# A change to a kernel

A Trainium2 kernel in raw Bass. Each change is traced through the code before it is run; then its result is given, and at the end why.

## The inputs

The reference program's inputs, by name, type and shape:

~~~text
x: float32 [32, 256, 256]
ctx_1024: float32 [32, 77, 256]
g_xattn: float32 [2]
g_ffn: float32 [2]
L0_xattn_Wq: float32 [256, 256]
L0_xattn_bq: float32 [256]
L0_xattn_Wkv: float32 [512, 256]
L0_xattn_bkv: float32 [512]
L0_xattn_Wo: float32 [256, 256]
L0_xattn_bo: float32 [256]
L0_ffn_w_freq_real: float32 [256, 256]
L0_ffn_w_freq_imag: float32 [256, 256]
L0_ffn_bias: float32 [256]
L1_xattn_wq: float32 [256, 256]
L1_xattn_wk: float32 [256, 256]
L1_xattn_wv: float32 [256, 256]
L1_xattn_wo: float32 [256, 256]
L1_xattn_rel_bias: float32 [32, 16]
L1_ffn_gate_w: float32 [8, 256]
L1_ffn_w_up: float32 [8, 512, 256]
L1_ffn_w_down: float32 [8, 256, 512]
L1_ffn_expert_bias: float32 [8]
~~~

## The kernel

This version passes the check below. Parts that the changes do not touch are left out, as marked.

~~~python
import math
from contextlib import ExitStack, contextmanager
import numpy as np
import concourse.bass as bass
from concourse import mybir
F32, F32R, BF16 = mybir.dt.float32, mybir.dt.float32r, mybir.dt.bfloat16
U32, I32 = mybir.dt.uint32, mybir.dt.int32
ALU, ACT, AX = mybir.AluOpType, mybir.ActivationFunctionType, mybir.AxisListType
P = 128
B, T, D = 32, 256, 256
S = 77
H, DH = 16, 16
G, HG = 2, 8
NC, NK = T // P, D // P
S0, S1 = 64, S - 64
NJ = HG // 2
MAIN, REST = HG * S0, HG * S1
KEYS = MAIN + REST
VW = DH + 1
GV = HG * VW
E, HID = 8, 512
# ... lines 22 to 31 stand in the diff
TURNS = ("t0", "a0", "t1", "t2", "a1", "t3")
def buckets(distance):
    nb, most = 16, 128
    rp = np.abs(distance)
    exact = nb // 2
    ratio = np.log(np.maximum(rp, 1).astype(np.float32) / np.float32(exact))
    large = exact + (ratio / np.float32(math.log(most / exact)) * np.float32(nb - exact)).astype(np.int32)
    return (distance > 0) * nb + np.where(rp < exact, rp, np.minimum(large, nb - 1))
def constants():
    p = np.arange(P)
    ident = np.eye(P)
    head_of_dim = p[:, None] // DH == np.arange(HG)
    head_of_rest = p[:, None] // S1 == np.arange(HG)
# ... lines 45 to 48 left out
    before = p[:, None] < p[None, :]
    k = np.arange(LINE)
    hot = np.zeros((32, LINE))
    hot[buckets(S - 1 - k), k] = 1
    a = 2 * np.pi * (np.outer(np.arange(D), np.arange(D)) % D) / D
    f = np.float32
    return {
        "c_ident": ident.astype(f), "c_head_of_dim": head_of_dim.astype(f), "c_head_of_rest": head_of_rest.astype(f),
        "c_expand": expand.astype(f), "c_before": before.astype(f), "c_hot": hot.astype(f),
        "c_cos": np.cos(a).astype(f), "c_sin": np.sin(a).astype(f),
    }
WQ0, WK0, WO0, WQ1, WK1, WO1, WF, WV0, WV1 = range(9)
# ... lines 61 to 67 stand in the diff
    part2 = ExitStack()
    def sbuf(ctx, name, shape, dt=F32):
        return ctx.enter_context(nc.sbuf_tensor(name, shape, dt))
    with keep:
        sems = {}
        def sem(name):
            if name not in sems:
                sems[name] = keep.enter_context(nc.semaphore(name))
            return sems[name]
        bank = [keep.enter_context(nc.psum_tensor(f"bank{i}", [P, 512], F32)) for i in range(5, 8)]
        sc = keep.enter_context(nc.psum_tensor("scores", [P, 5, 512], F32))
        bankA, bankB, bankC = bank
        ident = sbuf(keep, "ident", [P, P])
        run = sbuf(keep, "run", [P, E])
        token_id = sbuf(keep, "token_id", [P, NC])
        gates = sbuf(keep, "gates", [P, 4])
        first_row = sbuf(keep, "first_row", [P, E])
        tile_table = sbuf(keep, "tile_table", [1, 2 * NT], I32)
        sb1 = lambda name, shape, dt=F32: sbuf(part1, name, shape, dt)
# ... lines 87 to 142 left out
        score = sb1("score", [P, NC, E])
        biased = sb1("biased", [P, NC, E])
        top = sb1("top", [P, NC, E])
        top_i = sb1("top_i", [P, NC, E], U32)
        top_f = sb1("top_f", [P, NC, 2])
        hot = sb1("hot", [P, 2, NC, E])
        hot_s = sb1("hot_s", [P, 2, NC, E])
        weight = [sb1(f"weight{u}", [P, 2, NC]) for u in range(2)]
        hot_sum = sb1("hot_sum", [P, NC, E], BF16)
        place_e = sb1("place_e", [P, NC, E])
        hot_p = sb1("hot_p", [P, 2, NC, E])
        place_f = sb1("place_f", [P, 2, NC])
# ... lines 155 to 162 stand in the diff
        tiles_f = sb1("tiles_f", [P, E])
        until = sb1("until", [P, E])
        shift = sb1("shift", [P, E])
# ... lines 166 to 172 stand in the diff
        fft_in = pr[0][:].rearrange("p g j t -> p (g j t)").rearrange("p (n k d) -> p n k d", n=4, k=NK)
        w_raw = {w: pr[1][:].rearrange("p g j t -> p (g j t)").rearrange("p (n k d) -> p n k d", n=4, k=NK)[:, n]
                 for n, w in enumerate((WQ0, WK0, WO0, WV0))}
        w_raw |= {w: t[:] for w, t in ((WQ1, x[0]), (WK1, x[1]), (WO1, xn[0]), (WV1, xn[1]))}
        WEIGHTS = ((WQ0, "wq0_t"), (WK0, "wk0_t"), (WO0, "wo0_t"), (WV0, "wv0_t"),
                   (WQ1, "L1_xattn_wq"), (WK1, "L1_xattn_wk"), (WO1, "L1_xattn_wo"), (WV1, "L1_xattn_wv"))
        rflat = [r[:].rearrange("p j c d -> p (j c d)") for r in routed]
        fft_neg, fft_ut = (rflat[0][:, n * 512:(n + 1) * 512].rearrange("p (k d) -> p k d", k=NK) for n in range(2))
        fft_vt, wf_full = (rflat[1][:, n * 512:(n + 1) * 512].rearrange("p (k d) -> p k d", k=NK) for n in range(2))
        before_f = x_end[:, 0, 0:P]
        bias_f = pr[0][:].rearrange("p g j t -> p (g j) t")
        bias_rest_f = pr_rest[0][:]
# ... lines 185 to 190 left out
        bank_ht = (sc[:, 4], bankC[:])
        SMALL = 16 * 16
        TABLES = 16 * (2 + HG + 4 * NC)
        LINKS = 52
        TOKEN_BANKS = ((0, 0), (0, 1), (G, 0), (1, 0), (1, 1))
        def view(t, offset, dims, part0=0, parts=P):
            row = t[:].ap[0][0]
            return bass.AP(t, part0 * row + offset, [[row, parts], *dims])
        sb2 = lambda name, shape, dt=F32: sbuf(part2, name, shape, dt)
        part1.close()
        up_hi = sb2("up_hi", [P, E, NK * HID], F32R)
        up_lo = sb2("up_lo", [P, E, NK * HID], F32R)
# ... lines 203 to 209 stand in the diff
        relu = [sb2(f"relu{i}", [P, HID]) for i in range(2)]
        h = [sb2(f"h{i}", [P, HID]) for i in range(2)]
        ht_hi = [sb2(f"ht_hi{i}", [P, NH, P], F32R) for i in range(2)]
        ht_lo = [sb2(f"ht_lo{i}", [P, NH, P], F32R) for i in range(2)]
        y = [sb2(f"y{i}", [P, D]) for i in range(DEEP)]
        def passes(hi_a, lo_a, hi_b, lo_b):
            return ((hi_a, hi_b), (lo_a, hi_b), (hi_a, lo_b))
        def cols(t, l, u, g, tile):
            return t[:, l, u, g, tile * P:tile * P + (P if tile < NJ else REST)]
        def carrier(engine):
            engine.sem_inc(sem("carried"), 1)
        def num(t, per, more):
# ... lines 222 to 282 left out
        def part1_order(do, fori):
# ... lines 284 to 287 left out
            def first_half(t, before, after):
                half(do, (0, t, 0), True, steps(before, {5: [("values", 1, t)], 7: [("values_rest", 1, t)]}, spread_steps(0, 1, t), start_steps(1, t), after))
# ... lines 290 to 320 left out
            with fori(0, PAIRS - 1) as it:
# ... lines 322 to 340 left out
                do[stage](1, t)
        def in_order(fori, up, x_turn, down, h_turn):
            def step(k, j, end=None):
                if end is None or j + 1 < end:
                    up(k, j + 1)
                if end is None or j + 2 < end:
                    x_turn(k, j + 2)
                h_turn(k, j)
                if j > 0:
                    down(k, j - 1)
            x_turn(0, 0)
            up(0, 0)
# ... lines 353 to 362 stand in the diff
        block = keep.enter_context(nc.Block())
        @block.sync
        def _(sp):
            small = [
                (ident[:], a["c_ident"]), (head_of_dim[:], a["c_head_of_dim"]), (head_of_rest[:], a["c_head_of_rest"]),
                (before_f[:], a["c_before"]), (table[:], a["L1_xattn_rel_bias"]),
                (bq[:], a["L0_xattn_bq"].rearrange("(g p) -> p g", p=P)),
                (bk[:, 0, :], a["L0_xattn_bkv"][0:D].rearrange("(g p) -> p g", p=P)),
                (bv_row[:], a["L0_xattn_bkv"][D:2 * D].partition_broadcast(P)),
                (bo_row[:], a["L0_xattn_bo"].partition_broadcast(P)),
                (ffn_row[:], a["L0_ffn_bias"].partition_broadcast(P)),
                (eb_row[:], a["L1_ffn_expert_bias"].partition_broadcast(P)),
# ... lines 375 to 391 left out
            sp.wait_ge(sem("fft_done"), 1)
            sp.wait_ge(sem("w_split"), 2)
            line = bias_line.tensor
            for e in range(2):
                sp.dma_start(bias_f[e * S0:(e + 1) * S0],
                             bass.AP(line, e * LINE, [[1, S0], [2 * LINE, G * NJ], [1, T]])).then_inc(sem("tab_in"), 16)
            for hh in range(HG):
                sp.dma_start(bias_rest_f[hh * S1:(hh + 1) * S1],
                             bass.AP(line, hh * LINE + S0, [[1, S1], [HG * LINE, G], [1, T]])).then_inc(sem("tab_in"), 16)
            for c in range(NC):
                for g in range(G):
                    start = g * HG * LINE + c * P
# ... lines 404 to 410 stand in the diff
                for u in range(2):
                    wait(sp, f"c_hi_ready{u}", num(t, 1, 0))
                    wait(sp, f"c_lo_ready{u}", num(t, 1, 0))
                    sp.dma_start(ctx[u][:], a["ctx_t"][bass.ds(num(t, 2, u), 1), :, :]
                                 .rearrange("b (k p) s -> p (b k) s", p=P)).then_inc(sem(f"ctx_in{u}"), 16)
            def load_x(u, t):
                wait(sp, f"x_added{u}", num(t, 3, 0))
                sp.dma_start(x[u][:], a["x_rows"][bass.ds(num(t, 2 * T, u * T), T), :]
                             .rearrange("(c p) d -> p c d", p=P)).then_inc(sem(f"x_in{u}"), 16)
            def store_x(u, t):
                sp.wait_ge(sem(f"x_added{u}"), num(t, 3, 3))
                sp.dma_start(acc[bass.ds(num(t, 2 * T, u * T), T), :].rearrange("(c p) d -> p c d", p=P), x_end[:])\
                  .then_inc(sem(f"x_out{u}"), 16)
            part1_order({"loads": loads, "load_x": load_x, "store_x": store_x}, sp.Fori)
            sp.wait_ge(sem("ranks_done1"), PAIRS)
            sp.wait_ge(sem("id_next"), 2 * PAIRS)
            sp.wait_ge(sem("place_ready1"), PAIRS)
            for u in range(2):
                sp.wait_ge(sem(f"routed_ready{u}"), PAIRS)
# ... lines 430 to 436 stand in the diff
                    sp.wait_ge(sem("part_lo"), n - 3)
# ... lines 438 to 455 stand in the diff
            pool.memset(rows_each[:], float(T)).then_inc(sem("consts"), 1)
            pool.memset(bk[:, 1, :], 0.0).then_inc(sem("consts"), 1)
            pool.memset(ones_b[:], 1.0).then_inc(sem("consts"), 1)
            pool.iota(iota_e[:], pattern=[[1, E]], base=0, channel_multiplier=0,
                      allow_small_or_imprecise_dtypes=True).then_inc(sem("consts"), 1)
            pool.iota(first_row[:], pattern=[[CAP, E]], base=0, channel_multiplier=0,
                      allow_small_or_imprecise_dtypes=True).then_inc(sem("consts"), 1)
            pool.iota(run[:], pattern=[[CAP, E]], base=0, channel_multiplier=0,
                      allow_small_or_imprecise_dtypes=True).then_inc(sem("consts"), 1)
            pool.iota(token_id[:], pattern=[[P, NC]], base=0, channel_multiplier=1,
                      allow_small_or_imprecise_dtypes=True).then_inc(sem("consts"), 1)
# ... lines 467 to 474 stand in the diff
            pool.wait_ge(sem("line_done"), 1)
            pool.memset(vb[:], 0.0).then_inc(sem("vb_zero"), 1)
            pool.wait_ge(sem("vb_zero"), 1)
            for e in range(2):
                for l in range(2):
                    for u in range(2):
                        pool.memset(view(vb, (l * 2 + u) * G * NJ * GV + e * VW + DH,
                                         [[NJ * GV, G], [GV + 2 * VW, NJ], [1, 1]], e * S0, S0), 1.0).then_inc(sem("v_ones"), 1)
                pool.wait_ge(sem("v_ones"), 4 * (e + 1))
            pool.wait_ge(sem("small_in"), SMALL)
            for l in range(2):
                for u in range(2):
# ... lines 487 to 500 left out
            def norm(s, u, t):
                if s < 2:
                    pool.wait_ge(sem(f"xn_ready{u}"), num(t, 4, s + 1))
                    pool.tensor_tensor(x[u][:], x[u][:], (bo_row, ffn_row)[s][:, None, :].to_broadcast([P, NC, D]), ALU.add)\
                        .then_inc(sem(f"x_biased{u}"), 1)
            def spread(l, u, t, n):
# ... lines 507 to 513 left out
                pool.tensor_tensor(to[:, l, u, g, 0:MAIN].rearrange("p (h s) -> p h s", h=HG),
                                   k[:, l, g, u, None, 0:S0].to_broadcast([P, HG, S0]), mask.to_broadcast([P, HG, S0]), ALU.mult)
                pool.tensor_tensor(to[:, l, u, g, MAIN:KEYS].rearrange("p (h s) -> p h s", h=HG),
                                   k[:, l, g, u, None, S0:S].to_broadcast([P, HG, S1]), mask.to_broadcast([P, HG, S1]), ALU.mult)\
                    .then_inc(sem(f"kb_ready{l}{u}"), 1)
            def weights(u, t):
# ... lines 520 to 522 left out
                for j in range(2):
                    last = pool.tensor_tensor(hot_s[:, j], hot[:, j], score[:], ALU.mult)
                last.then_inc(sem(f"halved{u}"), 1)
                step = 1
                for width in (4, 2):
                    pool.wait_ge(sem(f"halved{u}"), num(t, 3, step))
                    pool.tensor_tensor(hot_s[:, :, :, 0:width], hot_s[:, :, :, 0:width], hot_s[:, :, :, width:2 * width], ALU.add)\
# ... lines 530 to 532 left out
                pool.tensor_tensor(weight[u][:], hot_s[:, :, :, 0], hot_s[:, :, :, 1], ALU.add).then_inc(sem(f"weight_ready{u}"), 1)
# ... lines 534 to 537 left out
                pool.tensor_tensor(token_id[:], token_id[:], rows_each[:], ALU.add).then_inc(sem("id_next"), 1)
            def send(u, t):
                pool.wait_ge(sem(f"place_ready{u}"), num(t, 1, 1))
                pool.wait_ge(sem(f"routed_ready{u}"), num(t, 1, 1))
                pool.wait_ge(sem(f"id_ready{u}"), num(t, 1, 1))
                carrier(pool)
                for j in range(2):
                    for c in range(NC):
                        pool.indirect_dma_start(
                            out=sorted_rows, out_offset=bass.IndirectOffsetOnAxis(ap=place[u][:, j, c:c + 1], axis=0),
                            in_=routed[u][:, j, c, :], in_offset=None).then_inc(sem(f"scattered{u}"), 16)
            pool.wait_ge(sem("consts"), 10)
            pool.wait_ge(sem("setup_vec"), 1)
            part1_order({
                "split_ctx": split_ctx, "stats0": lambda u, t: pow_var(0, u, t), "output": lambda l, u, t: pow_var(2 * l + 1, u, t),
                "ffn": lambda u, t: pow_var(2, u, t), "norm": norm, "spread": spread, "weights": weights, "send": send,
# ... lines 554 to 574 stand in the diff
            act.activation(gates[:], gates[:], ACT.Tanh).then_inc(sem("gates_ready"), 1)
            act.activation(expand[:], expand_raw, ACT.Copy).then_inc(sem("small_copied"), 1)
            act.activation(ident_r[:], ident[:], ACT.Copy).then_inc(sem("small_copied"), 1)
            act.activation(ident_b[:], ident[:], ACT.Copy).then_inc(sem("small_copied"), 1)
            act.activation(before_b[:], before_f[:], ACT.Copy).then_inc(sem("small_copied"), 1)
            act.activation(wg_hi[:], wg_raw[:], ACT.Copy).then_inc(sem("small_copied"), 1)
            act.wait_ge(sem("w_in"), 16 * len(WEIGHTS))
            act.wait_ge(sem("gates_ready"), 1)
            for w, _name in WEIGHTS:
                scale = gates[:, WO.index(w):WO.index(w) + 1] if w in WO else 1.0
                act.activation(w_hi[:, w], w_raw[w], ACT.Copy, scale=scale).then_inc(sem("w_hi_ready"), 1)
            act.wait_ge(sem("wf_sum"), 1)
# ... lines 587 to 618 left out
            def turn_max(u, t, l, g):
                act.wait_ge(sem(f"mt_done{u}"), num(t, 2 * G, l * G + g + 1))
                act.activation(neg_mx[u][:, g], sc[0:HG, G * g, 0:T], ACT.Copy, scale=-1.0).then_inc(sem(f"neg_mx_ready{u}"), 1)
            def exp(u, t, l, g):
# ... lines 623 to 626 left out
                if g < G:
                    act.activation(pr[u][:, g].rearrange("p j t -> p (j t)"), sc[:, 2 * g:2 * g + 2, :].rearrange("p b n -> p (b n)"),
                                   ACT.Exp, scale=scale).then_inc(sem(f"exp_done{u}"), 1)
                else:
                    act.activation(pr_rest[u][:].rearrange("p g t -> p (g t)"), sc[0:REST, 4, :], ACT.Exp, scale=scale)\
# ... lines 632 to 642 left out
                last.then_inc(sem(f"routed_ready{u}"), 1)
            part1_order({"split_ctx": split_ctx, "keys": keys, "turn": turn, "queries": queries, "turn_max": turn_max,
                         "exp": exp, "choose": choose, "weigh": weigh}, act.Fori)
            for n in range(2 * E):
                act.wait_ge(sem(f"raw_in{n % 4}"), 16 * (n // 4 + 1))
                act.activation((up_hi, down_hi)[n % 2][:, n // 2], raw[n % 4][:], ACT.Copy).then_inc(sem("part_hi"), 1)
            def xt_part(k, j):
                act.wait_ge(sem("xe_used"), k * DEEP + (j + 1))
                act.activation(xt_hi[j % 2][:].rearrange("p k t -> p (k t)"), sc[:, j % 2, 0:D], ACT.Copy).then_inc(sem("xt_hi_ready"), 1)
            def up_part(k, j):
                act.wait_ge(sem("up_done"), k * DEEP + (j + 1))
                act.activation(relu[j % 2][:], sc[:, 2 + j % 2, :], ACT.Relu).then_inc(sem("relu_ready"), 1)
# ... lines 655 to 661 stand in the diff
                act.activation(ht_hi[j % 2][:].rearrange("p k t -> p (k t)"), bank_ht[j % 2], ACT.Copy).then_inc(sem("ht_hi_ready"), 1)
            in_order(act.Fori, up_part, xt_part, down_part, ht_part)
        @block.vector
        def _(dve):
            links = [0]
            def link(ins, t=(0, 0)):
                links[0] += 1
                ins.then_inc(sem("dve_link"), 1)
                dve.wait_ge(sem("dve_link"), links[0] if isinstance(t[0], int) else t[0] * LINKS + links[0])
            dve.wait_ge(sem("fft_in"), 64)
            dve.tensor_scalar(fft_neg, fft_in[:, 3], -1.0, None, ALU.mult).then_inc(sem("fft_uv_out"), 1)
            dve.wait_ge(sem("fft_uv"), 1)
            dve.tensor_copy(fft_ut, sc[:, 0, :].rearrange("p (k n) -> p k n", k=NK)).then_inc(sem("fft_uv_out"), 1)
            dve.tensor_copy(fft_vt, sc[:, 1, :].rearrange("p (k n) -> p k n", k=NK)).then_inc(sem("fft_uv_out"), 1)
            dve.wait_ge(sem("line_done"), 1)
            dve.tensor_copy(line_sb, sc[0:H, 2, 0:LINE]).then_inc(sem("line_ready"), 1)
            dve.wait_ge(sem("gates_ready"), 1)
            link(dve.tensor_scalar(wf_gate[:], gates[:, 2:3], 1.0 / D, None, ALU.mult))
            link(dve.tensor_scalar(bo_row[:], bo_row[:], gates[:, 0:1], None, ALU.mult))
            link(dve.tensor_scalar(ffn_row[:], ffn_row[:], gates[:, 2:3], None, ALU.mult))
            dve.wait_ge(sem("w_in"), 16 * len(WEIGHTS))
            for n, (w, _name) in enumerate(WEIGHTS):
                dve.wait_ge(sem("w_hi_ready"), n + 1)
                scale = gates[:, WO.index(w):WO.index(w) + 1] if w in WO else 1.0
                last = dve.scalar_tensor_tensor(out=w_lo[:, w], in0=w_raw[w], scalar=scale, in1=w_hi[:, w],
                                                op0=ALU.mult, op1=ALU.subtract)
# ... lines 688 to 691 left out
            dve.tensor_scalar(wf_full, sc[:, 4, :].rearrange("p (k n) -> p k n", k=NK), wf_gate[:, 0:1], None, ALU.mult)\
# ... lines 693 to 704 left out
            def keys(l, t):
                dve.wait_ge(sem(f"k_hi_ready{l}"), num(t, 1, 1))
                for g in range(G):
                    last = dve.scalar_tensor_tensor(
                        out=k_lo[:, l, g].rearrange("p u s -> p (u s)"), in0=(bankA, bankC)[l][:, g * 2 * SP:(g + 1) * 2 * SP],
                        scalar=bk[:, l, g:g + 1], in1=k_hi[:, l, g].rearrange("p u s -> p (u s)"), op0=ALU.add, op1=ALU.subtract)
                last.then_inc(sem(f"k_lo_ready{l}"), 1)
            def stats_of(s, u, t):
# ... lines 713 to 722 left out
                dve.tensor_scalar(var[u][:], mv[u][:, :, 1], EPS, None, ALU.add).then_inc(sem(f"var_ready{u}"), 1)
            def norm(s, u, t):
# ... lines 725 to 728 left out
                for c in range(NC):
                    last = dve.tensor_scalar(to[:, c], rows[:, c], mv[u][:, c, 0:1], rstd[u][:, c:c + 1], ALU.subtract, ALU.mult)
# ... lines 731 to 735 left out
            def add_x(s, u, t):
# ... lines 737 to 741 left out
                dve.tensor_tensor((x_end if s == 2 else x[u])[:].rearrange("p c d -> p (c d)"), x[u][:].rearrange("p c d -> p (c d)"),
                                  bankB[:], ALU.add).then_inc(sem(f"x_added{u}"), 1)
                dve.wait_ge(sem(f"x_added{u}"), num(t, 3, s + 1))
                stats_of(s + 1, u, t)
            def values(u, t):
                dve.wait_ge(sem(f"v_done{u}"), num(t, 2, 1))
                for l in range(2):
                    for e in range(2):
# ... lines 750 to 752 left out
                        if l == 0:
                            last = dve.tensor_tensor(dst, src, view(bv_row, e * DH, pat, e * S0, S0), ALU.add)
# ... lines 755 to 757 left out
            def values_rest(u, t):
                dve.wait_ge(sem(f"v_done{u}"), num(t, 2, 2))
                wait(dve, f"v_ready{1 - u}", num(t, 2, 2 * u))
                link(dve.tensor_tensor(v_tmp[:], bankA[0:REST, 0:D], bv_row[0:REST, :], ALU.add), t)
                for g in range(G):
                    mask = head_of_rest[0:REST, :, None].to_broadcast([REST, HG, DH])
                    dve.tensor_tensor(vr[:, 0, u, g, :, 0:DH], v_tmp[:, g * P:(g + 1) * P].rearrange("p (h d) -> p h d", h=HG), mask, ALU.mult)
                    last = dve.tensor_tensor(vr[:, 1, u, g, :, 0:DH], bankA[0:REST, D + g * P:D + (g + 1) * P].rearrange("p (h d) -> p h d", h=HG), mask, ALU.mult)
                last.then_inc(sem(f"v_ready{u}"), 1)
            def queries_low(u, t, l, g):
                dve.wait_ge(sem(f"q_hi_ready{u}"), num(t, 2 * G, l * G + G))
                dve.scalar_tensor_tensor(
                    out=q_lo[u][:, g], in0=bankA[:, g * T:(g + 1) * T], scalar=bq[:, g:g + 1] if l == 0 else bk[:, 1, g:g + 1],
                    in1=q_hi[u][:, g], op0=ALU.add, op1=ALU.subtract).then_inc(sem(f"q_lo_ready{u}"), 1)
            def by_token(u, t, l, n):
                dve.wait_ge(sem(f"m_done{u}"), num(t, 10, l * 5 + n + 1))
                g, c = TOKEN_BANKS[n]
                if g < G:
                    dve.tensor_reduce(mx[u][:, c, g * HG:(g + 1) * HG], sc[:, NC * g + c, :].rearrange("p (h s) -> p h s", h=HG),
                                      AX.X, ALU.max).then_inc(sem(f"m_read{u}"), 1)
                else:
                    dve.tensor_reduce(mx_rest[:].rearrange("p c h -> p (c h)"), sc[:, 4, 0:NC * G * REST].rearrange("p (h s) -> p h s", s=S1),
# ... lines 780 to 784 left out
            def sums(u, t, l, c, g):
                if g == 0:
                    return
                o = sc[:, c, 0:H * VW].rearrange("p (h v) -> p h v", v=VW)
                dve.wait_ge(sem(f"pvc_done{u}"), num(t, 2 * NC, l * NC + c + 1))
                link(dve.reciprocal(rden[:, c], o[:, :, DH]), t)
                dve.tensor_tensor(xn[u][:, c].rearrange("p (h d) -> p h d", d=DH), o[:, :, 0:DH],
                                  rden[:, c, :, None].to_broadcast([P, H, DH]), ALU.mult).then_inc(sem(f"attn_ready{u}"), 1)
            def choose(u, t):
                dve.wait_ge(sem(f"es_ready{u}"), num(t, 1, 1))
                link(dve.tensor_scalar(e1[:], es[u][:], 1.0, None, ALU.add), t)
                wait(dve, f"weight_ready{1 - u}", num(t, 1, u))
                link(dve.reciprocal(score[:], e1[:]), t)
                link(dve.tensor_tensor(biased[:], score[:], eb_row[:, None, :].to_broadcast([P, NC, E]), ALU.add), t)
# ... lines 799 to 806 left out
            def columns(u, t):
# ... lines 808 to 813 left out
                dve.tensor_tensor(hot_sum[:], hot[:, 0], hot[:, 1], ALU.add).then_inc(sem(f"hot_ready{u}"), 1)
            def places(u, t):
                dve.wait_ge(sem(f"ranks_done{u}"), num(t, 1, 1))
                ranks = bankB
                link(dve.tensor_tensor(place_e[:], ranks[:, 0:NC * E].rearrange("p (c e) -> p c e", c=NC),
                                       run[:, None, :].to_broadcast([P, NC, E]), ALU.add), t)
                link(dve.tensor_tensor(place_e[:, 1], ranks[:, NC * E:NC * E + E], place_e[:, 1], ALU.add), t)
                for c in range(NC):
                    link(dve.tensor_tensor(run[:], ranks[:, (NC + c) * E:(NC + c + 1) * E], run[:], ALU.add), t)
                for j in range(2):
                    last = dve.tensor_tensor(hot_p[:, j], hot[:, j], place_e[:], ALU.mult)
                link(last, t)
                link(dve.tensor_reduce(place_f[:], hot_p[:], AX.X, ALU.add), t)
                wait(dve, f"scattered{u}", num(t, 64, 0))
                dve.tensor_copy(place[u][:], place_f[:]).then_inc(sem(f"place_ready{u}"), 1)
            @contextmanager
            def loop(start, end):
                before = links[0]
                with dve.Fori(start, end) as it:
                    yield it
                    assert links[0] - before == LINKS, links[0] - before
                links[0] = before + (end - start) * LINKS
            part1_order({
                "keys": keys, "stats0": lambda u, t: stats_of(0, u, t), "norm": norm, "turn_low": turn_low,
                "output": lambda l, u, t: add_x(2 * l, u, t), "ffn": lambda u, t: add_x(1, u, t), "values": values,
                "values_rest": values_rest, "queries_low": queries_low, "by_token": by_token, "join_max": join_max, "sums": sums,
                "choose": choose, "columns": columns, "places": places,
# ... lines 841 to 861 stand in the diff
                after(dve.scalar_tensor_tensor(out=rows_f[:], in0=past[:], scalar=step_of[0:1, e - 1:e], in1=rows_f[:],
                                               op0=ALU.mult, op1=ALU.add))
                if e > 1:
                    after(dve.tensor_tensor(expert_f[:], expert_f[:], past[:], ALU.add))
            after(dve.tensor_scalar(past[:], tile_no[:], until[0:1, E - 1:E], None, ALU.is_lt))
            after(dve.tensor_scalar(rows_f[:], rows_f[:], float(-IDLE), None, ALU.add))
            after(dve.tensor_tensor(rows_f[:], rows_f[:], past[:], ALU.mult))
            after(dve.tensor_scalar(rows_f[:], rows_f[:], float(IDLE), None, ALU.add))
            after(dve.tensor_copy(tile_table[:, 0:NT], rows_f[:]))
            dve.tensor_copy(tile_table[:, NT:2 * NT], expert_f[:]).then_inc(sem("table_ready"), 1)
            for n in range(2 * E):
                dve.wait_ge(sem("part_hi"), n + 1)
                dve.tensor_tensor((up_lo, down_lo)[n % 2][:, n // 2], raw[n % 4][:], (up_hi, down_hi)[n % 2][:, n // 2], ALU.subtract)\
                    .then_inc(sem("part_lo"), 1)
# ... lines 876 to 883 stand in the diff
            def up_part(k, j):
                dve.wait_ge(sem("relu_ready"), k * DEEP + (j + 1))
                dve.scalar_tensor_tensor(out=h[j % 2][:], in0=sc[:, 2 + j % 2, :], scalar=0.0, in1=relu[j % 2][:], op0=ALU.max, op1=ALU.mult)\
                   .then_inc(sem("h_ready"), 1)
            def ht_part(k, j):
                dve.wait_ge(sem("ht_hi_ready"), k * DEEP + (j + 1))
                dve.tensor_tensor(ht_lo[j % 2][:].rearrange("p k t -> p (k t)"), bank_ht[j % 2],
                                  ht_hi[j % 2][:].rearrange("p k t -> p (k t)"), ALU.subtract).then_inc(sem("ht_lo_ready"), 1)
            in_order(dve.Fori, up_part, xt_part, lambda k, j: None, ht_part)
        @block.tensor
        def _(pe):
            def product(dst, pairs):
# ... lines 896 to 901 left out
            for m in range(NK):
                part = slice(m * P, (m + 1) * P)
                product(sc[:, 0, m * D:(m + 1) * D], [(w[:, k, part], f[:, k]) for w, f in ((re, cos), (im, sin)) for k in range(NK)])
                last = product(sc[:, 1, m * D:(m + 1) * D], [(w[:, k, part], f[:, k]) for w, f in ((re, sin), (fft_neg, cos)) for k in range(NK)])
            last.then_inc(sem("fft_uv"), 1)
            pe.wait_ge(sem("small_in"), SMALL)
            product(sc[0:H, 2, 0:LINE], [(table[:], hot_raw)]).then_inc(sem("line_done"), 1)
            pe.wait_ge(sem("fft_uv_out"), 3)
            for m in range(NK):
                part = slice(m * P, (m + 1) * P)
                last = product(sc[:, 4, m * D:(m + 1) * D], [(w[:, k, part], f[:, k]) for w, f in ((fft_ut, cos), (fft_vt, sin)) for k in range(NK)])
# ... lines 913 to 939 left out
            def turn(name, u, t, more):
# ... lines 941 to 949 left out
                for k in range(NK):
                    for c in range(NC):
                        last = pe.transpose(bankC[:, k * T + c * P:k * T + (c + 1) * P], rows[:, c, k * P:(k + 1) * P], ident[:])
# ... lines 953 to 980 left out
            def by_token(u, t, l, n):
# ... lines 982 to 987 left out
                for g, c in (TOKEN_BANKS[n],) if n != 2 else [(g, c) for c in range(NC) for g in range(G)]:
                    b = c * G + g
                    dst, cut = (sc[:, NC * g + c], slice(0, MAIN)) if n != 2 else (sc[:, 4, b * REST:(b + 1) * REST], slice(MAIN, KEYS))
# ... lines 991 to 995 left out
            def turn_max(u, t, l, g):
                pe.wait_ge(sem(f"mx_ready{u}"), num(t, 2 * G, l * G + g + 1))
                for c in range(NC):
                    last = pe.transpose(sc[0:HG, G * g, c * P:(c + 1) * P], mx[u][:, c, g * HG:(g + 1) * HG], ident[:])
                last.then_inc(sem(f"mt_done{u}"), 1)
            def by_key(u, t, l, g, tiles):
# ... lines 1002 to 1004 left out
                for gg, j in [(g, j) for j in tiles] if g < G else [(n, NJ) for n in range(G)]:
                    rows = P if j < NJ else REST
                    dst = sc[:, 2 * gg + j // 2, (j % 2) * T:(j % 2 + 1) * T] if j < NJ else sc[0:REST, 4, gg * T:(gg + 1) * T]
# ... lines 1008 to 1014 left out
            def sums(u, t, l, c, g):
# ... lines 1016 to 1022 left out
                last = product(sc[:, c, g * GV:(g + 1) * GV], pairs)
# ... lines 1024 to 1033 left out
                pe.wait_ge(sem(f"hot_ready{u}"), num(t, 1, 1))
                flat = hot_sum[:].rearrange("p c e -> p (c e)")
                pe.matmul(bankB[:, 0:NC * E], before_b[:], flat, start=True, stop=True)
                pe.matmul(bankB[:, NC * E:2 * NC * E], ones_b[:], flat, start=True, stop=True).then_inc(sem(f"ranks_done{u}"), 1)
            pe.wait_ge(sem("setup_vec"), 1)
            pe.wait_ge(sem("setup_act"), 1)
            pe.wait_ge(sem("w_split"), 3)
            part1_order({
                "keys": keys, "keys_taken": keys_taken, "values": values, "values_rest": values_rest, "turn": turn, "output": output, "ffn": ffn,
                "queries": queries, "by_token": by_token, "turn_max": turn_max, "by_key": by_key, "sums": sums, "gate": gate,
                "places": places,
            }, pe.Fori)
# ... lines 1046 to 1058 stand in the diff
                e = experts.pop(("up", id(k), j)) if ("up", id(k), j) in experts else expert_of(k, j)
                pe.wait_ge(sem("xt_hi_ready"), k * DEEP + (j + 1))
                pe.wait_ge(sem("xt_lo_ready"), k * DEEP + (j + 1))
                product(sc[:, 2 + j % 2], [(m[:, n], w.rearrange("p e n -> p (e n)")[:, bass.ds(e * (NK * HID) + n * HID, HID)]) for n in range(NK)
                                           for m, w in passes(xt_hi[j % 2], xt_lo[j % 2], up_hi[:], up_lo[:])]).then_inc(sem("up_done"), 1)
            def h_turn(k, j):
                if j + 2 < 2 * DEEP:
                    experts["up", id(k), j + 2] = expert_of(k, j + 2)
                pe.wait_ge(sem("h_ready"), k * DEEP + (j + 1))
                for n in range(NH):
                    last = pe.transpose(bank_ht[j % 2][:, n * P:(n + 1) * P], h[j % 2][:, n * P:(n + 1) * P], ident[:])
                last.then_inc(sem("ht_done"), 1)
            def down(k, j):
# ... lines 1072 to 1076 left out
                product((bankA, bankB)[j % 2][:, 0:D], [(m[:, n], w.rearrange("p e n -> p (e n)")[:, bass.ds(e * (NH * D) + n * D, D)]) for n in range(NH)
                                                        for m, w in passes(ht_hi[j % 2], ht_lo[j % 2], down_hi[:], down_lo[:])]).then_inc(sem("down_done"), 1)
            in_order(pe.Fori, up, x_turn, down, h_turn)
        part2.close()
_CONSTANTS = constants()
def kernel(**inputs):
    import concourse.bacc as bacc
    from concourse.bass_utils import run_bass_kernel_spmd
    nc = bacc.Bacc("TRN2", target_bir_lowering=False, num_devices=1)
    arrays = {k: np.asarray(v) for k, v in inputs.items()}
    kv = arrays.pop("L0_xattn_Wkv")
    arrays["wq0_t"] = arrays.pop("L0_xattn_Wq").T
    arrays["wk0_t"] = kv[:D].T
    arrays["wv0_t"] = kv[D:].T
    arrays["wo0_t"] = arrays.pop("L0_xattn_Wo").T
    arrays["w_gate_t"] = arrays.pop("L1_ffn_gate_w").T
    arrays["w_up_t"] = arrays.pop("L1_ffn_w_up").transpose(0, 2, 1)
    arrays["w_down_t"] = arrays.pop("L1_ffn_w_down").transpose(0, 2, 1)
    arrays["ctx_t"] = arrays.pop("ctx_1024")[:, ::-1].transpose(0, 2, 1)
    arrays["x_rows"] = arrays.pop("x").reshape(TOK, D)
# ... lines 1097 to 1103 stand in the diff
~~~

## The check

Each version is built for the chip and then run in the instruction-level simulator with its race detector on. The run must end, and the outputs must be finite and agree with the reference within bounds. A version can fail by a data race, a semaphore race, a deadlock, NaN or inf, wrong values, a read of memory that it has not written, or a refusal by the build. The simulator fills memory that was never written with NaN and refuses most reads of bytes that still belong to an earlier tile.

## Change 1, to the kernel above

~~~diff
--- before.py
+++ after.py
@@ -22,10 +22,14 @@
 NH = HID // P
 TOK = B * T
 PAIRS = B // 2
-CAP = TOK + P
+NB = 2
+ROWS = NB * P
+CAP = TOK + ROWS
 IDLE = E * CAP
-NT = 2 * TOK // P + E
+NT = 2 * TOK // ROWS + E
+BLOCKS = NB * NT
 DEEP = 8
+RING = DEEP // NB
 ROW = D + 1
 EPS = 1e-5
 LINE = T + S - 1
@@ -61,7 +65,7 @@
 WQ, WK, WO = (WQ0, WQ1), (WK0, WK1), (WO0, WO1)
 def build(nc, a, out):
     acc = out
-    sorted_rows = nc.dram_tensor("sorted_rows", [IDLE + P, ROW], F32, kind="Internal").ap()
+    sorted_rows = nc.dram_tensor("sorted_rows", [IDLE + ROWS, ROW], F32, kind="Internal").ap()
     bias_line = nc.dram_tensor("bias_line", [H, LINE], F32, kind="Internal").ap()
     keep = ExitStack()
     part1 = ExitStack()
@@ -155,8 +159,8 @@
         place = [sb1(f"place{u}", [P, 2, NC], U32) for u in range(2)]
         routed = [sb1(f"routed{u}", [P, 2, NC, ROW]) for u in range(2)]
         own_row = sb1("own_row", [P, 1])
-        ends_f = sb1("ends_f", [P, E + 1])
-        ends = sb1("ends", [P, E + 1], U32)
+        ends_f = sb1("ends_f", [P, NB, E + 1])
+        ends = sb1("ends", [P, NB * (E + 1)], U32)
         count = sb1("count", [P, E])
         count_i = sb1("count_i", [P, E], I32)
         tiles_i = sb1("tiles_i", [P, E], I32)
@@ -166,7 +170,7 @@
         step_of = sb1("step_of", [P, E])
         tile_no, rows_f, expert_f, past = (xn[0][:].rearrange("p c d -> p (c d)")[0:1, NT:2 * NT], xn[0][:].rearrange("p c d -> p (c d)")[0:1, 0:NT], xn[1][:].rearrange("p c d -> p (c d)")[0:1, 0:NT],
                                   xn[1][:].rearrange("p c d -> p (c d)")[0:1, NT:2 * NT])
-        zero_rows = sb1("zero_rows", [P, ROW])
+        zero_rows = sb1("zero_rows", [P, NB, ROW])
         wf_gate = sb1("wf_gate", [P, 1])
         mark_act = sb1("mark_act", [P, 1])
         mark_dve = sb1("mark_dve", [P, 1])
@@ -203,7 +207,7 @@
         down_hi = sb2("down_hi", [P, E, NH * D], F32R)
         down_lo = sb2("down_lo", [P, E, NH * D], F32R)
         raw = [sb2(f"raw{i}", [P, 1024]) for i in range(4)]
-        xe = [sb2(f"xe{i}", [P, ROW]) for i in range(DEEP)]
+        xe = [sb2(f"xe{i}", [P, NB, ROW]) for i in range(RING)]
         ids = [sb2(f"ids{i}", [P, 1], U32) for i in range(DEEP)]
         xt_hi = [sb2(f"xt_hi{i}", [P, NK, P], F32R) for i in range(2)]
         xt_lo = [sb2(f"xt_lo{i}", [P, NK, P], F32R) for i in range(2)]
@@ -353,10 +357,10 @@
             x_turn(0, 1)
             for j in range(DEEP):
                 step(0, j)
-            with fori(0, NT // DEEP - 2) as k:
+            with fori(0, BLOCKS // DEEP - 2) as k:
                 for j in range(DEEP, 2 * DEEP):
                     step(k, j)
-            k = NT // DEEP - 2
+            k = BLOCKS // DEEP - 2
             for j in range(DEEP, 2 * DEEP):
                 step(k, j, 2 * DEEP)
             down(k, 2 * DEEP - 1)
@@ -404,7 +408,7 @@
                     sp.dma_start(bias_t_f[:, c, g], bass.AP(line, start, [[1, P], [LINE, HG], [1, S0]])).then_inc(sem("tab_in"), 16)
                     sp.dma_start(bias_t_rest_f[:, c, g], bass.AP(line, start + S0, [[1, P], [LINE, HG], [1, S1]])).then_inc(sem("tab_in"), 16)
             sp.wait_ge(sem("zero_ready"), 2)
-            sp.dma_start(acc[TOK:TOK + P, :], zero_rows[:, 0:D]).then_inc(sem("acc_zero"), 16)
+            sp.dma_start(acc[TOK:TOK + ROWS, :].rearrange("(b p) d -> p b d", p=P), zero_rows[:, :, 0:D]).then_inc(sem("acc_zero"), 16)
             sp.wait_ge(sem("setup_vec"), 1)
             sp.wait_ge(sem("setup_act"), 1)
             def loads(t):
@@ -430,7 +434,7 @@
                 sp.wait_ge(sem(f"x_out{u}"), PAIRS * 16)
                 sp.wait_ge(sem(f"scattered{u}"), PAIRS * 64)
             sp.wait_ge(sem("table_ready"), 1)
-            sp.wait_ge(sem("ended"), 16 * (E + 1))
+            sp.wait_ge(sem("ended"), 16 * NB * (E + 1))
             for n in range(2 * E):
                 if n >= 4:
                     sp.wait_ge(sem("part_hi"), n - 3)
@@ -438,18 +442,19 @@
                 name, k = (("w_up_t", NK), ("w_down_t", NH))[n % 2]
                 sp.dma_start(raw[n % 4][:].rearrange("p (k n) -> p k n", k=k),
                              a[name][n // 2].rearrange("(k p) n -> p k n", p=P)).then_inc(sem(f"raw_in{n % 4}"), 16)
-            def load(k, j):
-                if j >= DEEP:
-                    sp.wait_ge(sem("xe_used"), k * DEEP + (j - DEEP + 1))
-                    sp.wait_ge(sem("ids_ready"), k * DEEP + (j - DEEP + 1))
+            def load(k, i):
+                if i >= RING:
+                    sp.wait_ge(sem("xe_used"), k * DEEP + NB * (i - RING + 1))
+                    sp.wait_ge(sem("ids_ready"), k * DEEP + NB * (i - RING + 1))
                 carrier(sp)
-                row = sp.value_load(tile_table[0:1, bass.ds(k * DEEP + j, 1)], min_val=0, max_val=IDLE)
-                sp.dma_start(xe[j % DEEP][:], sorted_rows[bass.ds(row, P), :]).then_inc(sem(f"xe_in{j % DEEP}"), 16)
-            for j in range(DEEP):
-                load(0, j)
-            with sp.Fori(0, NT // DEEP - 1) as k:
-                for j in range(DEEP):
-                    load(k, DEEP + j)
+                row = sp.value_load(tile_table[0:1, bass.ds(k * RING + i, 1)], min_val=0, max_val=IDLE)
+                sp.dma_start(xe[i % RING][:], sorted_rows[bass.ds(row, ROWS), :].rearrange("(b p) d -> p b d", p=P))\
+                  .then_inc(sem(f"xe_in{i % RING}"), 16)
+            for i in range(RING):
+                load(0, i)
+            with sp.Fori(0, NT // RING - 1) as k:
+                for i in range(RING):
+                    load(k, RING + i)
         @block.gpsimd
         def _(pool):
             pool.memset(half_power[:], -0.5).then_inc(sem("consts"), 1)
@@ -467,8 +472,8 @@
             pool.iota(tile_table[:, 0:NT], pattern=[[1, NT]], base=0, channel_multiplier=0).then_inc(sem("consts"), 1)
             pool.iota(own_row[:], pattern=[[0, 1]], base=0, channel_multiplier=1,
                       allow_small_or_imprecise_dtypes=True).then_inc(sem("consts"), 1)
-            pool.memset(zero_rows[:, 0:D], 0.0).then_inc(sem("zero_ready"), 1)
-            pool.iota(zero_rows[:, D:ROW], pattern=[[0, 1]], base=TOK, channel_multiplier=1,
+            pool.memset(zero_rows[:, :, 0:D], 0.0).then_inc(sem("zero_ready"), 1)
+            pool.iota(zero_rows[:, :, D], pattern=[[P, NB]], base=TOK, channel_multiplier=1,
                       allow_small_or_imprecise_dtypes=True).then_inc(sem("zero_ready"), 1)
             pool.wait_ge(sem("bias_t_ready"), 2)
             pool.wait_ge(sem("small_copied"), 5)
@@ -554,21 +559,22 @@
             }, pool.Fori)
             pool.wait_ge(sem("ends_ready"), 1)
             pool.wait_ge(sem("zero_ready"), 2)
-            for e in range(E + 1):
+            for e in range(NB * (E + 1)):
                 pool.indirect_dma_start(out=sorted_rows, out_offset=bass.IndirectOffsetOnAxis(ap=ends[:, e:e + 1], axis=0),
-                                        in_=zero_rows[:], in_offset=None).then_inc(sem("ended"), 16)
+                                        in_=zero_rows[:, e // (E + 1), :], in_offset=None).then_inc(sem("ended"), 16)
             pool.wait_ge(sem("acc_zero"), 16)
             for u in range(2):
                 pool.wait_ge(sem(f"x_out{u}"), 16 * PAIRS)
-            with pool.Fori(0, NT // DEEP) as k:
+            with pool.Fori(0, BLOCKS // DEEP) as k:
                 for j in range(DEEP):
                     pool.wait_ge(sem("y_ready"), k * DEEP + (j + 1))
                     pool.wait_ge(sem("ids_ready"), k * DEEP + (j + 1))
-                    pool.wait_ge(sem("added"), k * (DEEP * 16) + j * 16)
+                    if j % NB == 0:
+                        pool.wait_ge(sem("added"), k * (DEEP * 16) + j * 16)
                     carrier(pool)
                     pool.indirect_dma_start(out=acc, out_offset=bass.IndirectOffsetOnAxis(ap=ids[j][:], axis=0),
                                             in_=y[j][:], in_offset=None, compute_op=ALU.add).then_inc(sem("added"), 16)
-            pool.wait_ge(sem("added"), NT * 16)
+            pool.wait_ge(sem("added"), BLOCKS * 16)
         @block.scalar
         def _(act):
             act.wait_ge(sem("small_in"), SMALL)
@@ -655,7 +661,7 @@
             def down_part(k, j):
                 act.wait_ge(sem("down_done"), k * DEEP + (j + 1))
                 if j >= DEEP:
-                    act.wait_ge(sem("added"), k * (DEEP * 16) + (j + 1 - DEEP) * 16)
+                    act.wait_ge(sem("added"), k * (DEEP * 16) + ((j - DEEP) // NB + 1) * NB * 16)
                 act.activation(y[j % DEEP][:], (bankA, bankB)[j % 2][:, 0:D], ACT.Copy, scale=gates[:, 3:4]).then_inc(sem("y_ready"), 1)
             def ht_part(k, j):
                 act.wait_ge(sem("ht_done"), k * DEEP + (j + 1))
@@ -841,21 +847,22 @@
             }, loop)
             after = link
             after(dve.tensor_copy(tile_no[:], tile_table[:, 0:NT]))
-            after(dve.tensor_scalar(ends_f[:, 0:E], run[:], own_row[:, 0:1], None, ALU.add))
-            after(dve.tensor_scalar(ends_f[:, E:E + 1], own_row[:], float(IDLE), None, ALU.add))
-            dve.tensor_copy(ends[:], ends_f[:]).then_inc(sem("ends_ready"), 1)
+            for b in range(NB):
+                after(dve.tensor_scalar(ends_f[:, b, 0:E], run[:], own_row[:, 0:1], float(b * P), ALU.add, ALU.add))
+                after(dve.tensor_scalar(ends_f[:, b, E:E + 1], own_row[:], float(IDLE + b * P), None, ALU.add))
+            dve.tensor_copy(ends[:], ends_f[:].rearrange("p b e -> p (b e)")).then_inc(sem("ends_ready"), 1)
             after(dve.tensor_tensor(count[:], run[:], first_row[:], ALU.subtract))
-            after(dve.tensor_scalar(count_i[:], count[:], float(P - 1), None, ALU.add))
-            after(dve.tensor_scalar(tiles_i[:], count_i[:], P.bit_length() - 1, None, ALU.arith_shift_right))
+            after(dve.tensor_scalar(count_i[:], count[:], float(ROWS - 1), None, ALU.add))
+            after(dve.tensor_scalar(tiles_i[:], count_i[:], ROWS.bit_length() - 1, None, ALU.arith_shift_right))
             after(dve.tensor_copy(tiles_f[:], tiles_i[:]))
             after(dve.tensor_copy(until[:, 0:1], tiles_f[:, 0:1]))
             for e in range(1, E):
                 after(dve.tensor_tensor(until[:, e:e + 1], until[:, e - 1:e], tiles_f[:, e:e + 1], ALU.add))
-            after(dve.scalar_tensor_tensor(out=shift[:, 1:E], in0=until[:, 0:E - 1], scalar=float(-P), in1=first_row[:, 1:E],
+            after(dve.scalar_tensor_tensor(out=shift[:, 1:E], in0=until[:, 0:E - 1], scalar=float(-ROWS), in1=first_row[:, 1:E],
                                            op0=ALU.mult, op1=ALU.add))
             after(dve.tensor_copy(step_of[:, 0:1], shift[:, 1:2]))
             after(dve.tensor_tensor(step_of[:, 1:E - 1], shift[:, 2:E], shift[:, 1:E - 1], ALU.subtract))
-            after(dve.tensor_scalar(rows_f[:], tile_no[:], float(P), None, ALU.mult))
+            after(dve.tensor_scalar(rows_f[:], tile_no[:], float(ROWS), None, ALU.mult))
             after(dve.tensor_scalar(expert_f[:], tile_no[:], until[0:1, 0:1], None, ALU.is_ge))
             for e in range(1, E):
                 after(dve.tensor_scalar(past[:], tile_no[:], until[0:1, e - 1:e], None, ALU.is_ge))
@@ -876,8 +883,8 @@
             def xt_part(k, j):
                 dve.wait_ge(sem("xe_used"), k * DEEP + (j + 1))
                 if j >= DEEP:
-                    dve.wait_ge(sem("added"), k * (DEEP * 16) + (j + 1 - DEEP) * 16)
-                dve.tensor_copy(ids[j % DEEP][:], xe[j % DEEP][:, D:ROW]).then_inc(sem("ids_ready"), 1)
+                    dve.wait_ge(sem("added"), k * (DEEP * 16) + ((j - DEEP) // NB + 1) * NB * 16)
+                dve.tensor_copy(ids[j % DEEP][:], xe[j // NB % RING][:, j % NB, D:ROW]).then_inc(sem("ids_ready"), 1)
                 dve.wait_ge(sem("xt_hi_ready"), k * DEEP + (j + 1))
                 dve.tensor_tensor(xt_lo[j % 2][:].rearrange("p k t -> p (k t)"), sc[:, j % 2, 0:D],
                                   xt_hi[j % 2][:].rearrange("p k t -> p (k t)"), ALU.subtract).then_inc(sem("xt_lo_ready"), 1)
@@ -1046,13 +1053,13 @@
             pe.wait_ge(sem("part_hi"), 2 * E)
             pe.wait_ge(sem("part_lo"), 2 * E)
             def expert_of(k, j):
-                return pe.value_load(tile_table[0:1, bass.ds(k * DEEP + (j + NT), 1)], min_val=0, max_val=E - 1)
+                return pe.value_load(tile_table[0:1, bass.ds(k * RING + (j // NB + NT), 1)], min_val=0, max_val=E - 1)
             def x_turn(k, j):
                 if j > 2:
                     experts["down", id(k), j - 3] = expert_of(k, j - 3)
-                pe.wait_ge(sem(f"xe_in{j % DEEP}"), k * 16 + (j // DEEP + 1) * 16)
+                pe.wait_ge(sem(f"xe_in{j // NB % RING}"), k * 16 + (j // DEEP + 1) * 16)
                 for n in range(NK):
-                    last = pe.transpose(sc[:, j % 2, n * P:(n + 1) * P], xe[j % DEEP][:, n * P:(n + 1) * P], ident[:])
+                    last = pe.transpose(sc[:, j % 2, n * P:(n + 1) * P], xe[j // NB % RING][:, j % NB, n * P:(n + 1) * P], ident[:])
                 last.then_inc(sem("xe_used"), 1)
             experts = {}
             def up(k, j):
@@ -1097,7 +1104,7 @@
     arrays |= _CONSTANTS
     arrays = {k: np.ascontiguousarray(v) for k, v in arrays.items()}
     aps = {k: nc.dram_tensor(k, v.shape, mybir.dt.from_np(v.dtype), kind="ExternalInput").ap() for k, v in arrays.items()}
-    out = nc.dram_tensor("out", [TOK + P, D], F32, kind="ExternalOutput").ap()
+    out = nc.dram_tensor("out", [TOK + ROWS, D], F32, kind="ExternalOutput").ap()
     build(nc, aps, out)
     result = run_bass_kernel_spmd(nc, [arrays], core_ids=[0]).results[0]["out"]
     return result[:TOK].reshape(B, T, D)
~~~

### Trace

1. Hunks, in order.
   - Constants: NB=2, ROWS=256, CAP=8448, IDLE=67584, NT=72, BLOCKS=144, RING=4.
   - `sorted_rows` becomes IDLE+256 rows.
   - `ends_f` and `ends` become 18 columns, `zero_rows` becomes [P,2,257], and `xe` becomes 4 slots of [P,2,257].
   - `in_order` trip counts come from BLOCKS.
   - The `acc_zero` DMA covers 256 rows. The `ended` target is 288.
   - sync `load` is per 256-row tile (`xe_in0..3`).
   - The pool memset/iota take 3-D forms. There are 18 end scatters. The `added` wait is kept only at even j.
   - act and dve `added` waits are rounded to pairs.
   - dve builds the ends and table with 256. PE indexes experts and xe by `j // NB`. `out` grows to TOK+256 rows.

2. Trip counts. Blocks: 8 in the prologue, `fori(0, 16)` times 8 = 128, last k=16 gives 136..143; total 144. Loads: 4 + 17*4 = 72, last index 16*4+7 = 71. Pool: 18*8 = 144, final wait 144*16 = 2304. All three agree.

3. Table indices. `k * RING + (j // NB + NT)`: block 8k+j belongs to tile 4k+j//2. In the loop j reaches 17 with k=15: 60+8+72 = 140. Last: 64+7+72 = 143, the end of `[1, 2*NT]`. The views into `xn` reach 144 of 512 columns.

4. Is the tile count enough? The sum of ceil(c/256) over 8 experts with 16384 routed rows is below 64+8 = 72. `ROWS.bit_length() - 1` is 8 and the added constant is 255, so this is ceil. `shift` = first_row - 256*until, which makes rows_f = e*CAP + 256*(tile within expert). All values stay far below 2^24. Idle tiles give rows_f = IDLE and expert 7, inside both `max_val` bounds. IDLE+256 rows is exactly the size of `sorted_rows`.

5. Does any tile read a row never written? The last tile of an expert with c rows ends at most at c+255. Ends are run+own_row+128b, covering c..c+255. With c ≤ 8192 the top is 8447 < CAP, so no expert reaches its neighbour. Column E gives IDLE+0..255. Flattened `ends` column b*9+e is matched by `zero_rows[:, e // (E + 1), :]`. Every row read is written, and sync waits `ended` 16*2*9 = 288, which is all 18 DMAs.

6. New operands. `iota(zero_rows[:, :, D], pattern=[[P, NB]], base=TOK, channel_multiplier=1)` writes [P,2] with TOK+p+128b, up to 8447, inside `out`'s 8448 rows. The memset writes columns 0:D of both halves; `zero_ready` 2 covers both. The `acc_zero` source [P,2,256] meets a destination of p b d, equal shapes. `tensor_scalar(..., own_row[:, 0:1], float(b * P), ALU.add, ALU.add)` is a pointer scalar plus an immediate on fp32 SBUF. Each link is waited, and the copy to `ends` follows all four. The xe DMA keeps partitions in dim 0 on the SBUF side, which the DMA rules need.

7. xe ring. Load i=4, k=0 waits `xe_used` ≥ 2 and `ids_ready` ≥ 2: blocks 0 and 1, the whole former tile of slot 0. Middle: k=5, i=6 waits 40+6 = 46, covering blocks 44 and 45 of tile 22; the load is tile 26, slot 2. Last: k=16, i=7 waits 128+8 = 136, tile 67 released, tile 71 loaded. PE wait for j=8,k=0: slot 0, (1+1)*16 = 32, second load. j=17,k=0: slot 0, 48, third load (tile 8). The next load on a slot cannot start before both blocks are used, so 16-fold counts cannot mix. dve's ids read follows `xe_used`, which follows the DMA.

8. Pairs of accumulates in flight. Odd j drops its `added` wait, so blocks 2m and 2m+1 may overlap on `acc`. The Trainium skill's DMA page warns that an accumulate loses another write of the same bytes landing in between, and that indices must be unique within one DMA. Can their ids coincide? Both blocks lie in one tile, hence one expert. A token's two choices are distinct experts by top-two selection (those lines are partly omitted), so its real ids are distinct. Padding rows come from the 256 end rows with 256 distinct ids TOK..TOK+255. An idle tile has TOK..+127 and TOK+128..+255. The rows are disjoint. A cross-expert repeat lies in another tile, and even j waits k*128+j*16, every earlier DMA in full. The `send` loop likewise has four unordered scatters into one tensor at disjoint rows, so treating the whole tensor as touched is not how that traffic is judged; for accumulates this remains the less certain point.

9. Counts on `added`. act/dve at j=8: (0+1)*2*16 = 32; j=9: 32; j=10: 64; j=15: 128; j=17: 160. DMA 2 is issued only after 32, so 32 means both 0 and 1 are complete and nothing else could fill it. An unrounded 16 would have been ambiguous; the rounding closes it.

10. Is a slot rewritten early? act's `down_part(k, 7)` for k ≥ 1 has no `added` wait, yet writes y[7]. The same block was `xt_part(k-1, 15)` on dve, which waited (k-1)*128+128. PE `up` waits `xt_lo_ready`, then `h_ready`, `down_done` and act follow. So block 8k-1 was added before y[7] is rewritten. ids[j%8] is written only after the pair's wait.

11. Can rounding deadlock? `xt_part(0, 8)` runs in step 6 and needs block 1 added; `down(0, 1)` was issued in step 2, and pool needs only `y_ready` 2 and `ids_ready` 2. At the loop's x_turn(k,16), step 14, block 8k+9 is needed, with down issued in step 10. Load of tile 4 needs only two blocks turned. No cycle.

12. Space. xe stays 8*257*4 = 4*514*4 = 8224 bytes. Part one grows 1028+36+36 = 1100, `tile_table` shrinks by 512. Part one's list is partly omitted, so its total cannot be formed. Does part two overwrite `zero_rows` early? sync waits `ended` before the first raw load. Its other reader, the `acc_zero` DMA, is waited by pool only in the printed lines; whether those bytes are reused depends on the omitted layout.

13. Weighing. Every count, row bound and id set follows through. The riskiest new access is the unordered pair of accumulating scatters into `acc`, closed by `base=TOK ... pattern=[[P, NB]]` giving distinct padding ids and by `if j % NB == 0` waiting all earlier pairs. Residual doubt lies in SBUF space or the detector's view of that pair. The forecast is a pass.

Verdict before the run: it passes the check (chance of passing: 84 in 100).

### Result

The version passed the check. It also gave the right result on a Trainium2 chip.

## Why change 1 passed

A near version failed with a data race:

~~~text
RaceCondition: Single-core race (core 0)
READ(out) without proper synchronization with prior op WRITE(out) that updates added to 112, but this READ only waited on added >= 96. Both are SDMA packets (numbered per (queue, engine) ring, over the whole run, in the order their producers registered them): prior is packet #152 on SWDGE queue 0 (qPoolDynamic) engine 8; current is packet #153 on SWDGE queue 0 (qPoolDynamic) engine 8: same ring (engine 8), but no packet from #152 up to (not including) #153 carries DMB, and a bit on the later packet itself orders nothing before it. Remedy: DMB on the earlier packet (or one between them) if the  [cut]
[cut]
~~~

From that version to this one (the hunks that bear on the fault; 2 others are left out):

~~~diff
--- before.py
+++ after.py
@@ -171,5 +171,5 @@
         tile_no, rows_f, expert_f, past = (xn[0][:].rearrange("p c d -> p (c d)")[0:1, NT:2 * NT], xn[0][:].rearrange("p c d -> p (c d)")[0:1, 0:NT], xn[1][:].rearrange("p c d -> p (c d)")[0:1, 0:NT],
                                   xn[1][:].rearrange("p c d -> p (c d)")[0:1, NT:2 * NT])
-        zero_rows = sb1("zero_rows", [P, ROW])
+        zero_rows = sb1("zero_rows", [P, NB, ROW])
         wf_gate = sb1("wf_gate", [P, 1])
         mark_act = sb1("mark_act", [P, 1])
@@ -473,6 +473,6 @@
             pool.iota(own_row[:], pattern=[[0, 1]], base=0, channel_multiplier=1,
                       allow_small_or_imprecise_dtypes=True).then_inc(sem("consts"), 1)
-            pool.memset(zero_rows[:, 0:D], 0.0).then_inc(sem("zero_ready"), 1)
-            pool.iota(zero_rows[:, D:ROW], pattern=[[0, 1]], base=TOK, channel_multiplier=1,
+            pool.memset(zero_rows[:, :, 0:D], 0.0).then_inc(sem("zero_ready"), 1)
+            pool.iota(zero_rows[:, :, D], pattern=[[P, NB]], base=TOK, channel_multiplier=1,
                       allow_small_or_imprecise_dtypes=True).then_inc(sem("zero_ready"), 1)
             pool.wait_ge(sem("bias_t_ready"), 2)
@@ -562,5 +562,5 @@
             for e in range(NB * (E + 1)):
                 pool.indirect_dma_start(out=sorted_rows, out_offset=bass.IndirectOffsetOnAxis(ap=ends[:, e:e + 1], axis=0),
-                                        in_=zero_rows[:], in_offset=None).then_inc(sem("ended"), 16)
+                                        in_=zero_rows[:, e // (E + 1), :], in_offset=None).then_inc(sem("ended"), 16)
             pool.wait_ge(sem("acc_zero"), 16)
             for u in range(2):
~~~

The easiest place to break is the pair of accumulating scatters into `acc` that overlap because the `added` wait stands only under `if j % NB == 0`. They are safe only if the two blocks of one 256-row tile never name the same row. The line that keeps this right is `pool.iota(zero_rows[:, :, D], pattern=[[P, NB]], base=TOK, channel_multiplier=1`, with `in_=zero_rows[:, e // (E + 1), :]`: the padding ids are TOK+p and TOK+128+p, 256 distinct values.

The near version kept one id per partition, TOK+p, and sent it for both halves. A tile with more than 128 padding rows, or an idle tile, then names the same `out` row in both blocks. The message fits: the prior write brings `added` to 112, so it is DMA 6, and the current one waited on 96, so it is DMA 7. These are blocks 6 and 7, both of tile 3; likely that tile is an expert's last, with more than 128 padding rows. The message adds that one ring does not order them.

The deciding rule is on the DMA page and agrees with the message: an accumulate must wait for an earlier access to the same bytes. Real ids in a pair are distinct because a tile holds one expert; the top-two selection is only partly printed.

The trace in hindsight. The forecast was right. Step 8 decided it: distinct padding ids inside a pair, and a full wait at each even block.

Step 3 is false in "In the loop j reaches 17" for the expert index: `expert_of` reaches 16, through `up(k, j + 1)`; only `x_turn` reaches 17. The index is still 60+8+72 = 140.

The other numbers recount: 144 blocks, 72 loads, 288 on `ended`, row 8447, waits of 46 and 136, 1100 bytes of growth.

Step 8 leaned on left-out selection lines and guessed how the checker judges rows; the pass, beside the near failure, settles that for this pair. Step 12 rested on the left-out layout; the pass settles the space and reuse doubts.

To carry over. When a wait between accumulating indirect DMAs is thinned to one per pair, list the destination ids of both DMAs, padding and idle rows included, and check that none repeats across the pair.
